# A change to a kernel

A Trainium2 kernel in Tile for eight cores. Each change is traced through the code before it is run; then its result is given, and at the end why.

## The inputs

From the reference program:

~~~python
kernel_name = 'mk_perceiver_d1_seqx_r2_7343de'
~~~

The reference program's inputs, by name, type and shape, before any split over the cores:

~~~text
x: bfloat16 [16, 64, 512]
ctx_1024: bfloat16 [16, 1601, 512]
L0_xattn_Wq: bfloat16 [512, 512]
L0_xattn_bq: bfloat16 [512]
L0_xattn_Wkv: bfloat16 [512, 1024]
L0_xattn_bkv: bfloat16 [1024]
L0_xattn_Wout: bfloat16 [512, 512]
L0_xattn_bout: bfloat16 [512]
L0_attn_Wq: bfloat16 [512, 512]
L0_attn_Wk: bfloat16 [512, 512]
L0_attn_Wv: bfloat16 [512, 512]
L0_attn_Wo: bfloat16 [512, 512]
L0_ffn_w1: bfloat16 [8, 2048, 512]
L0_ffn_w2: bfloat16 [8, 512, 1024]
L0_ffn_router_w: bfloat16 [8, 512]
~~~

## The kernel

This version passes the check below.

~~~python
import concourse.bass as bass
from concourse import mybir
from concourse.masks import make_identity
BF = mybir.dt.bfloat16
F32 = mybir.dt.float32
AF = mybir.ActivationFunctionType
ALU = mybir.AluOpType
AX = mybir.AxisListType
GROUPS = [list(range(8))]
SCALE = 32 ** -0.5
LC = 1601
NJ = 13
def input_shard_spec():
    a = ("core_a", "core_b", "hbm")
    return {
        "x": (a, None, None),
        "ctx_1024": (a, None, None),
        "L0_ffn_w1": (a, None, None),
        "L0_ffn_w2": (a, None, None),
    }
class K:
    pass
def setup(tc, ins, k):
    nc = tc.nc
    w = k.w
    k.x16 = [w.tile([64, 512], BF, name=f"x16_{b}") for b in range(2)]
    for b in range(2):
        nc.scalar.dma_start(out=k.x16[b][:], in_=ins["x"][b])
    k.wkv = w.tile([128, 4, 512, 2], BF, name="wkv")
    nc.sync.dma_start(
        out=k.wkv[:].rearrange("p k c two -> p k (c two)"),
        in_=ins["L0_xattn_Wkv"].rearrange("(k p) c -> p k c", p=128),
    )
    k.wq = w.tile([128, 4, 512], BF, name="wq")
    nc.sync.dma_start(out=k.wq[:], in_=ins["L0_xattn_Wq"].rearrange("(k p) c -> p k c", p=128))
    k.ctxT = []
    for b in range(2):
        row = []
        for c in range(4):
            n = 512 if c < 3 else 80
            row.append(k.cx.tile([128, 4, n], BF, name=f"ctxT{b}_{c}"))
        k.ctxT.append(row)
    def load_ctx(b):
        for c in range(4):
            t0, n = (c * 512, 512) if c < 3 else (LC - 80, 80)
            nc.sync.dma_start_transpose(out=k.ctxT[b][c][:], in_=ins["ctx_1024"][b, t0 : t0 + n, :])
    k.bk = w.tile([128, 4, 2], BF, name="bk")
    nc.scalar.dma_start(out=k.bk[:], in_=ins["L0_xattn_bkv"].rearrange("(g p two) -> p g two", p=128, two=2))
    k.bq = w.tile([1, 512], BF, name="bq")
    nc.scalar.dma_start(out=k.bq[:], in_=ins["L0_xattn_bq"].rearrange("(o c) -> o c", o=1))
    k.bout = w.tile([1, 512], BF, name="bout")
    nc.scalar.dma_start(out=k.bout[:], in_=ins["L0_xattn_bout"].rearrange("(o c) -> o c", o=1))
    k.bkvrow = w.tile([1, 1024], BF, name="bkvrow")
    nc.scalar.dma_start(out=k.bkvrow[:], in_=ins["L0_xattn_bkv"].rearrange("(o c) -> o c", o=1))
    k.rw = w.tile([8, 512], BF, name="rw")
    nc.scalar.dma_start(out=k.rw[:], in_=ins["L0_ffn_router_w"][:, :])
    load_ctx(0)
    k.wo = w.tile([128, 2, 2, 512], BF, name="wout")
    wsrc = ins["L0_xattn_Wout"].rearrange("(g p hh d) c -> g hh p d c", g=2, p=4, hh=2, d=32)
    for g in range(2):
        for hh in range(2):
            for p in range(4):
                nc.scalar.dma_start(out=k.wo[32 * p : 32 * p + 32, g, hh, :], in_=wsrc[g, hh, p])
    load_ctx(1)
    k.lin = {}
    for nm in ("Wq", "Wk", "Wv", "Wo"):
        t = w.tile([128, 4, 512], BF, name="lin" + nm)
        nc.sync.dma_start_transpose(out=t[:], in_=ins["L0_attn_" + nm][:, :])
        k.lin[nm] = t
    k.w1T = w.tile([128, 4, 2048], BF, name="w1T")
    for i in range(4):
        nc.sync.dma_start_transpose(
            out=k.w1T[:, :, i * 512 : (i + 1) * 512], in_=ins["L0_ffn_w1"][0, i * 512 : (i + 1) * 512, :]
        )
    k.w2T = w.tile([128, 8, 512], BF, name="w2T")
    nc.sync.dma_start_transpose(out=k.w2T[:], in_=ins["L0_ffn_w2"][0])
    k.ident = w.tile([128, 128], BF, name="ident")
    make_identity(nc, k.ident[:])
    k.id64 = w.tile([128, 64], BF, name="id64")
    nc.vector.tensor_add(k.id64[:], k.ident[:, 0:64], k.ident[:, 64:128])
    k.ones = w.tile([1, 128], BF, name="ones")
    nc.vector.memset(k.ones[:], 1.0)
    k.onecol = w.tile([128, 1], BF, name="onecol")
    nc.vector.memset(k.onecol[:], 1.0)
    k.hm = w.tile([128, 4], F32, name="hm")
    nc.vector.memset(k.hm[:], 0.0)
    for r in range(4):
        nc.vector.memset(k.hm[32 * r : 32 * r + 32, r : r + 1], 1.0)
    k.nhalf = w.tile([128, 1], F32, name="nhalf")
    nc.vector.memset(k.nhalf[:], -0.5)
    k.wv = w.tile([128, 4, 512], BF, name="wv")
    nc.gpsimd.tensor_copy(k.wv[:], k.wkv[:, :, :, 1])
    k.bk32 = w.tile([128, 4], F32, name="bk32")
    nc.vector.tensor_copy(k.bk32[:], k.bk[:, :, 0])
def layernorm(tc, k, src, out_bf, pool, tag):
    nc = tc.nc
    st = pool.tile([64, nc.vector.BN_STATS_DIM], F32, name="st_" + tag, tag="st")
    nc.vector.bn_stats(st[:], src)
    mv = pool.tile([64, nc.vector.BN_AGGR_DIM], F32, name="mv_" + tag, tag="mv")
    nc.vector.bn_aggr(mv[:], st[:])
    ve = pool.tile([64, 2], F32, name="ve_" + tag, tag="ve")
    nc.vector.tensor_scalar(ve[:, 0:1], mv[:, 1:2], 1e-5, None, op0=ALU.add)
    nc.gpsimd.tensor_tensor(ve[:, 1:2], ve[:, 0:1], k.nhalf[0:64, :], op=ALU.pow)
    nc.vector.tensor_scalar(out_bf, src, mv[:, 0:1], ve[:, 1:2], op0=ALU.subtract, op1=ALU.mult)
def transpose64(tc, k, src, dst, psum):
    nc = tc.nc
    tp = psum.tile([128, 4, 64], BF, name="tp", tag="c")
    for i in range(4):
        nc.tensor.transpose(tp[:, i, :], src[:, i * 128 : (i + 1) * 128], k.ident[0:64, 0:64])
    nc.vector.tensor_copy(dst, tp[:])
def queries(tc, k):
    nc = tc.nc
    k.xnT = k.w.tile([128, 4, 2, 64], BF, name="xn1T")
    for b in range(2):
        xn = k.t.tile([64, 512], BF, name="xn1", tag="xn")
        layernorm(tc, k, k.x16[b][:], xn[:], k.t, f"q{b}")
        transpose64(tc, k, xn, k.xnT[:, :, b, :], k.psM)
    k.QT = k.w.tile([128, 4, 2, 64], BF, name="QT")
    qp = k.psM.tile([128, 4, 128], F32, name="qp", tag="c")
    for g in range(4):
        for kt in range(4):
            nc.tensor.matmul(
                qp[:, g, :],
                lhsT=k.wq[:, kt, g * 128 : (g + 1) * 128],
                rhs=k.xnT[:, kt].rearrange("p b t -> p (b t)"),
                start=(kt == 0),
                stop=False,
            )
        nc.tensor.matmul(qp[:, g, :], lhsT=k.bq[:, g * 128 : (g + 1) * 128], rhs=k.ones[:], start=False, stop=True)
    nc.vector.tensor_copy(k.QT[:].rearrange("p g b t -> p g (b t)"), qp[:])
def residual_bias(tc, k):
    nc = tc.nc
    bvp = k.psM.tile([128, 4], F32, name="bvp", tag="c")
    bvperm = k.t.tile([1, 2, 2, 4, 32], BF, name="bvperm", tag="bvperm")
    nc.vector.tensor_copy(
        bvperm[:].rearrange("o g hh p d -> o g p hh d"),
        k.bkvrow[:].rearrange("o (g p hh d two) -> o g p hh d two", g=2, p=4, hh=2, two=2)[:, :, :, :, :, 1],
    ) if False else None
    src = k.bkvrow[:].rearrange("o (g p hh d two) -> o g p hh d two", g=2, p=4, hh=2, two=2)
    for g in range(2):
        for hh in range(2):
            nc.vector.tensor_copy(bvperm[:, g, hh], src[:, g, :, hh, :, 1])
    for g in range(2):
        for hh in range(2):
            i = g * 2 + hh
            nc.tensor.matmul(
                bvp[:, i : i + 1],
                lhsT=bvperm[:, g, hh].rearrange("o p d -> o (p d)"),
                rhs=k.ones[:, 0:1],
                start=True,
                stop=True,
            )
    bvc = k.w.tile([128, 4, 64], BF, name="bvc")
    nc.vector.tensor_copy(bvc[:], bvp[:].unsqueeze(2).to_broadcast([128, 4, 64]))
    rp = k.psM.tile([64, 512], F32, name="rp", tag="c")
    for i in range(4):
        nc.tensor.matmul(rp[:], lhsT=bvc[:, i, :], rhs=k.wo[:, i // 2, i % 2, :], start=(i == 0), stop=False)
    nc.tensor.matmul(rp[:], lhsT=k.ones[:, 0:64], rhs=k.bout[:], start=False, stop=True)
    k.xres = []
    for b in range(2):
        xr = k.w.tile([64, 512], F32, name=f"xres{b}")
        nc.vector.tensor_add(xr[:], rp[:], k.x16[b][:])
        k.xres.append(xr)
def attention(tc, k, b):
    nc = tc.nc
    KT, V = k.KT[b], k.V[b]
    O = k.psA.tile([128, 8, 33], F32, name=f"O{b}", tag="O")
    def kproj(c):
        src = k.ctxT[b][c]
        s0, n, t0 = (0, 512, c * 512) if c < 3 else (15, 65, 1536)
        for g in range(4):
            p = k.psM.tile([128, 512], F32, name="kp", tag="kv")
            for kt in range(4):
                nc.tensor.matmul(
                    p[:, 0:n],
                    lhsT=k.wkv[:, kt, g * 128 : (g + 1) * 128, 0],
                    rhs=src[:, kt, s0 : s0 + n],
                    start=(kt == 0),
                    stop=(kt == 3),
                )
            nc.vector.tensor_scalar(KT[:, g, t0 : t0 + n], p[:, 0:n], k.bk32[:, g : g + 1], None, op0=ALU.add)
    def vproj(jt):
        c = jt // 4
        s0, n = ((jt % 4) * 128, 128) if jt < 12 else (15, 65)
        src = k.ctxT[b][c]
        p = k.psM.tile([128, 512], F32, name="vp", tag="kv")
        for kt in range(4):
            nc.tensor.matmul(
                p[0:n, :], lhsT=src[:, kt, s0 : s0 + n], rhs=k.wv[:, kt, :], start=(kt == 0), stop=(kt == 3)
            )
        nc.vector.tensor_copy(V[0:n, jt, :, 0:32], p[0:n, :].rearrange("p (h d) -> p h d", d=32))
    def scores(u):
        jts = [2 * u, 2 * u + 1] if u < 6 else [12]
        n = 128 if u < 6 else 65
        m = len(jts)
        S = k.psA.tile([128, 4, 2, 4, 64], F32, name="S", tag="S")
        for ji, jt in enumerate(jts):
            for g in range(4):
                for r in range(4):
                    nc.tensor.matmul(
                        S[0:n, r, ji, g, :],
                        lhsT=KT[32 * r : 32 * r + 32, g, jt * 128 : jt * 128 + n],
                        rhs=k.QT[32 * r : 32 * r + 32, g, b, :],
                        start=True,
                        stop=True,
                    )
        P = k.pp.tile([128, 4, 2, 4, 64], BF, name="P", tag="P")
        nc.scalar.activation(P[0:n, :, 0:m], S[0:n, :, 0:m], AF.Exp, scale=SCALE)
        return P, jts, n
    def pv(P, jts, n):
        for ji, jt in enumerate(jts):
            for g in range(4):
                for r in range(4):
                    hh, p = r % 2, 2 * g + r // 2
                    nc.tensor.matmul(
                        O[64 * hh : 64 * hh + 64, p, :],
                        lhsT=P[0:n, r, ji, g, :],
                        rhs=V[0:n, jt, 4 * g + r, :],
                        start=(jt == 0 and g == 0 and r < 2),
                        stop=(jt == 12 and g == 3 and r >= 2),
                        skip_group_check=True,
                    )
    prev = None
    for c in range(4):
        kproj(c)
        for u in ((2 * c, 2 * c + 1) if c < 3 else (6,)):
            cur = scores(u)
            for jt in cur[1]:
                vproj(jt)
            if prev is not None:
                pv(*prev)
            prev = cur
    pv(*prev)
    ri = k.t.tile([128, 8], F32, name="ri", tag="ri")
    nc.vector.reciprocal(ri[:], O[:, :, 32])
    On = k.t.tile([128, 8, 32], BF, name="On", tag="On")
    nc.vector.tensor_tensor(On[:], O[:, :, 0:32], ri[:].unsqueeze(2).to_broadcast([128, 8, 32]), op=ALU.mult)
    return On
def featuremap(tc, k, src, dst, n, shape, tag):
    nc = tc.nc
    mn = k.t.tile(shape, F32, name="fm_mn" + tag, tag="fm_mn" + tag)
    nc.vector.tensor_scalar(mn[:], src, 0.0, None, op0=ALU.min)
    ex = k.t.tile(shape, F32, name="fm_ex" + tag, tag="fm_ex" + tag)
    nc.scalar.activation(ex[:], mn[:], AF.Exp)
    nc.vector.scalar_tensor_tensor(dst, src, 0.0, ex[:], op0=ALU.max, op1=ALU.add)
def chain(tc, k, b, On):
    nc = tc.nc
    ps = k.psM
    tp = ps.tile([128, 2, 128], BF, name="tpo", tag="c")
    for g in range(2):
        nc.tensor.transpose(tp[:, g, :], On[:, 4 * g : 4 * g + 4, :].rearrange("q p d -> q (p d)"), k.ident[:])
    OT = k.t.tile([128, 2, 128], BF, name="OT", tag="OT")
    nc.vector.tensor_copy(OT[:], tp[:])
    xp = ps.tile([64, 512], F32, name="xp", tag="c")
    for g in range(2):
        for hh in range(2):
            nc.tensor.matmul(
                xp[:],
                lhsT=OT[:, g, 64 * hh : 64 * hh + 64],
                rhs=k.wo[:, g, hh, :],
                start=(g == 0 and hh == 0),
                stop=(g == 1 and hh == 1),
            )
    x1 = k.t.tile([64, 512], F32, name="x1", tag="x1")
    nc.vector.tensor_add(x1[:], xp[:], k.xres[b][:])
    xn = k.t.tile([64, 512], BF, name="xn2", tag="xn")
    layernorm(tc, k, x1[:], xn[:], k.t, f"a{b}")
    xT = k.t.tile([128, 4, 64], BF, name="xn2T", tag="xnT")
    transpose64(tc, k, xn, xT[:], ps)
    kp = ps.tile([64, 512], F32, name="lkp", tag="kv")
    for kt in range(4):
        nc.tensor.matmul(kp[:], lhsT=xT[:, kt, :], rhs=k.lin["Wk"][:, kt, :], start=(kt == 0), stop=(kt == 3))
    kf = k.t.tile([64, 512], BF, name="kf", tag="kf")
    featuremap(tc, k, kp[:], kf[:], 64, [64, 512], "k")
    vp = ps.tile([64, 512], F32, name="lvp", tag="kv")
    for kt in range(4):
        nc.tensor.matmul(vp[:], lhsT=xT[:, kt, :], rhs=k.lin["Wv"][:, kt, :], start=(kt == 0), stop=(kt == 3))
    vb = k.t.tile([64, 512], BF, name="vb", tag="vb")
    nc.scalar.activation(vb[:], vp[:], AF.Copy)
    qp = ps.tile([128, 4, 64], F32, name="lqp", tag="c")
    for g in range(4):
        for kt in range(4):
            nc.tensor.matmul(
                qp[:, g, :],
                lhsT=k.lin["Wq"][:, kt, g * 128 : (g + 1) * 128],
                rhs=xT[:, kt, :],
                start=(kt == 0),
                stop=(kt == 3),
            )
    qf = k.t.tile([128, 4, 64], BF, name="qf", tag="qf")
    featuremap(tc, k, qp[:], qf[:], 128, [128, 4, 64], "q")
    kvp = ps.tile([128, 4, 4, 32], F32, name="kvp", tag="kv")
    ksp = ps.tile([128, 4], F32, name="ksp", tag="kv")
    for g in range(4):
        nc.tensor.matmul(
            kvp[:, g].rearrange("p h d -> p (h d)"),
            lhsT=kf[:, g * 128 : (g + 1) * 128],
            rhs=vb[:, g * 128 : (g + 1) * 128],
            start=True,
            stop=True,
        )
        nc.tensor.matmul(
            ksp[:, g : g + 1], lhsT=kf[:, g * 128 : (g + 1) * 128], rhs=k.onecol[0:64, :], start=True, stop=True
        )
    kvbd = k.t.tile([128, 4, 4, 32], BF, name="kvbd", tag="kvbd")
    hm = k.hm[:].unsqueeze(2).to_broadcast([128, 4, 32])
    for g in range(4):
        nc.vector.tensor_tensor(kvbd[:, g], kvp[:, g], hm, op=ALU.mult)
    ksbd = k.t.tile([128, 4, 4], BF, name="ksbd", tag="ksbd")
    nc.vector.tensor_tensor(
        ksbd[:],
        ksp[:].unsqueeze(2).to_broadcast([128, 4, 4]),
        k.hm[:].unsqueeze(1).to_broadcast([128, 4, 4]),
        op=ALU.mult,
    )
    npm = ps.tile([64, 512], F32, name="npm", tag="kv")
    dpm = ps.tile([64, 16], F32, name="dpm", tag="c")
    for g in range(4):
        nc.tensor.matmul(
            npm[:, g * 128 : (g + 1) * 128],
            lhsT=qf[:, g, :],
            rhs=kvbd[:, g].rearrange("p h d -> p (h d)"),
            start=True,
            stop=True,
        )
        nc.tensor.matmul(dpm[:, g * 4 : g * 4 + 4], lhsT=qf[:, g, :], rhs=ksbd[:, g, :], start=True, stop=True)
    rd = k.t.tile([64, 16], F32, name="rd", tag="rd")
    nc.vector.tensor_scalar(rd[:], dpm[:], 1e-6, None, op0=ALU.add)
    nc.vector.reciprocal(rd[:], rd[:])
    at = k.t.tile([64, 16, 32], BF, name="at", tag="at")
    nc.vector.tensor_tensor(
        at[:],
        npm[:].rearrange("p (h d) -> p h d", d=32),
        rd[:].unsqueeze(2).to_broadcast([64, 16, 32]),
        op=ALU.mult,
    )
    aT = k.t.tile([128, 4, 64], BF, name="aT", tag="xnT")
    transpose64(tc, k, at[:].rearrange("p h d -> p (h d)"), aT[:], ps)
    op = ps.tile([64, 512], F32, name="lop", tag="c")
    for kt in range(4):
        nc.tensor.matmul(op[:], lhsT=aT[:, kt, :], rhs=k.lin["Wo"][:, kt, :], start=(kt == 0), stop=(kt == 3))
    x2 = k.t.tile([64, 512], F32, name="x2", tag="x2")
    nc.vector.tensor_add(x2[:], op[:], x1[:])
    x2b = k.t.tile([64, 512], BF, name="x2b", tag="x2b")
    nc.gpsimd.tensor_copy(x2b[:], x2[:])
    x3 = k.t.tile([64, 512], BF, name="xn3", tag="xn")
    layernorm(tc, k, x2[:], x3[:], k.t, f"f{b}")
    pay = k.w.tile([128, 4, 64], BF, name=f"pay{b}")
    transpose64(tc, k, x3, pay[:], ps)
    xl = ps.tile([128, 256], F32, name="xl", tag="c")
    for hh in range(2):
        nc.tensor.matmul(
            xl[64 * hh : 64 * hh + 64, :],
            lhsT=k.ident[0:64, 0:64],
            rhs=x2b[:, hh * 256 : (hh + 1) * 256],
            start=True,
            stop=True,
        )
    k.x2l[b] = k.w.tile([128, 256], BF, name=f"x2l{b}")
    nc.vector.tensor_copy(k.x2l[b][:], xl[:])
    return pay
def allgather(tc, k, every, mine, pat):
    with tc.collective(replica_groups=GROUPS, shared_outs=[every], sems=1) as cc:
        (r,) = cc.sems
        inc = cc.remote_dma_broadcast_einops(every, mine, remote_sem=r, repeat=pat)
        cc.wait_inc(r, inc, acquire=[every])
def alltoall(tc, k, recv, send, pat):
    with tc.collective(replica_groups=GROUPS, shared_outs=[recv], sems=1) as cc:
        (r,) = cc.sems
        inc = cc.remote_dma_broadcast_einops(recv, send, remote_sem=r, rearrange=pat)
        cc.wait_inc(r, inc, acquire=[recv])
def router(tc, k, b, pay):
    nc = tc.nc
    gp = k.psM.tile([128, 8], F32, name="gp", tag="c")
    for hh in range(2):
        for kt in range(4):
            nc.tensor.matmul(
                gp[64 * hh : 64 * hh + 64, :],
                lhsT=pay[:, kt, :],
                rhs=k.rwT[:, kt, :],
                start=(kt == 0),
                stop=(kt == 3),
            )
    lg = k.t.tile([128, 8], F32, name="lg", tag="lg")
    nc.vector.tensor_copy(lg[:], gp[:])
    mx = k.t.tile([128, 8], F32, name="mx", tag="mx")
    nc.vector.max(mx[:], lg[:])
    sh = k.t.tile([128, 8], F32, name="sh", tag="sh")
    nc.vector.tensor_scalar(sh[:], lg[:], mx[:, 0:1], None, op0=ALU.subtract)
    ex = k.t.tile([128, 8], F32, name="rex", tag="rex")
    sm = k.t.tile([128, 1], F32, name="rsm", tag="rsm")
    nc.scalar.activation(ex[:], sh[:], AF.Exp, accum_out=sm[:])
    nc.vector.reciprocal(sm[:], sm[:])
    cb = k.t.tile([128, 8], F32, name="cb", tag="cb")
    nc.vector.scalar_tensor_tensor(cb[:], lg[:], mx[:, 1:2], ex[:], op0=ALU.is_ge, op1=ALU.mult)
    nc.vector.tensor_scalar(cb[:], cb[:], sm[:, 0:1], 0.5, op0=ALU.mult, op1=ALU.mult)
    D = k.w.tile([128, 8, 64], BF, name=f"D{b}")
    for e in range(8):
        nc.vector.tensor_scalar(D[:, e, :], k.id64[:], cb[:, e : e + 1], None, op0=ALU.mult)
    return D
def ffn(tc, k, b, every):
    nc = tc.nc
    y = k.fy.tile([128, 8, 512], BF, name="y", tag="y")
    for i in range(8):
        gp = k.psF.tile([128, 512], F32, name="gate", tag="g")
        up = k.psF.tile([128, 512], F32, name="up", tag="u")
        for dst, off in ((gp, 0), (up, 1024)):
            for kt in range(4):
                nc.tensor.matmul(
                    dst[:],
                    lhsT=k.w1T[:, kt, off + i * 128 : off + (i + 1) * 128],
                    rhs=every[:, :, kt, :],
                    start=(kt == 0),
                    stop=(kt == 3),
                )
        th = k.fy.tile([128, 512], BF, name="th", tag="th")
        nc.scalar.activation(th[:], gp[:], AF.Tanh, scale=0.5)
        sg = k.fy.tile([128, 512], F32, name="sg", tag="sg")
        nc.vector.scalar_tensor_tensor(sg[:], th[:], 1.0, gp[:], op0=ALU.add, op1=ALU.mult)
        nc.vector.tensor_tensor(y[:, i, :], sg[:], up[:], op=ALU.mult)
    send = k.fy.tile([128, 8, 256], BF, name="ysend", tag="ysend")
    for cp in range(4):
        o2 = k.psM.tile([128, 2, 256], F32, name="o2", tag="kv")
        for ci in range(2):
            c = cp * 2 + ci
            for kt in range(8):
                for hh in range(2):
                    nc.tensor.matmul(
                        o2[64 * hh : 64 * hh + 64, ci, :],
                        lhsT=y[:, kt, c * 64 : (c + 1) * 64],
                        rhs=k.w2T[:, kt, hh * 256 : (hh + 1) * 256],
                        start=(ci == 0 and kt == 0),
                        stop=(ci == 1 and kt == 7),
                        skip_group_check=True,
                    )
        if cp % 2 == 0:
            nc.vector.tensor_copy(send[:, cp * 2 : cp * 2 + 2, :], o2[:])
        else:
            nc.scalar.activation(send[:, cp * 2 : cp * 2 + 2, :], o2[:], AF.Copy)
    return send
def finish(tc, k, b, recv, D, out):
    nc = tc.nc
    fp = k.psM.tile([128, 256], F32, name="fp", tag="c")
    for e in range(8):
        for hh in range(2):
            h0 = 64 * hh
            nc.tensor.matmul(
                fp[h0 : h0 + 64, :],
                lhsT=D[h0 : h0 + 64, e, :],
                rhs=recv[h0 : h0 + 64, e, :],
                start=(e == 0),
                stop=(e == 7),
            )
    fin = k.fy.tile([128, 256], BF, name="fin", tag="fin")
    nc.vector.tensor_add(fin[:], fp[:], k.x2l[b][:])
    fe = k.fy.tile([128, 8, 256], BF, name="fe", tag="fe")
    allgather(tc, k, fe[:], fin[:], "R p f -> S p R f")
    ov = out.rearrange("(R b) t (hh f) -> b hh t R f", b=2, hh=2)
    for hh in range(2):
        eng = nc.sync if hh == 0 else nc.scalar
        eng.dma_start(out=ov[b, hh], in_=fe[64 * hh : 64 * hh + 64])
def kernel(tc, ins, outs):
    nc = tc.nc
    out = outs[0]
    k = K()
    with (
        tc.sbuf_pool(name="w", bufs=1) as w,
        tc.sbuf_pool(name="t", bufs=1) as t,
        tc.psum_pool(name="psM", bufs=1) as psM0,
    ):
        k.w, k.t = w, t
        class PS:
            def tile(self, shape, dt, name, tag):
                return psM0.tile(shape, dt, name=name, tag=tag, bufs=2 if tag == "kv" else 1)
        k.psM = PS()
        k.x2l = [None, None]
        every, D = [], []
        with (
            tc.sbuf_pool(name="cx", bufs=1) as cx,
            tc.psum_pool(name="psA", bufs=1) as psA,
            tc.sbuf_pool(name="pp", bufs=2) as pp,
        ):
            k.cx, k.psA, k.pp = cx, psA, pp
            setup(tc, ins, k)
            rp = k.psM.tile([128, 4, 8], BF, name="rwp", tag="c")
            for kt in range(4):
                nc.tensor.transpose(rp[:, kt, :], k.rw[:, kt * 128 : (kt + 1) * 128], k.ident[0:8, 0:8])
            k.rwT = w.tile([128, 4, 8], BF, name="rwT")
            nc.vector.tensor_copy(k.rwT[:], rp[:])
            queries(tc, k)
            residual_bias(tc, k)
            k.KT = [w.tile([128, 4, LC], BF, name=f"KT{b}") for b in range(2)]
            k.V = [w.tile([128, NJ, 16, 33], BF, name=f"V{b}") for b in range(2)]
            for b in range(2):
                nc.gpsimd.memset(k.V[b][:, :, :, 32], 1.0)
            for b in range(2):
                On = attention(tc, k, b)
                pay = chain(tc, k, b, On)
                ev = w.tile([128, 8, 4, 64], BF, name=f"every{b}")
                allgather(
                    tc, k, ev[:].rearrange("p R k t -> p R (k t)"), pay[:].rearrange("p k t -> p (k t)"), "R p f -> S p R f"
                )
                every.append(ev)
                D.append(router(tc, k, b, pay))
        with tc.psum_pool(name="psF", bufs=2) as psF, tc.sbuf_pool(name="fy", bufs=2) as fy:
            k.psF, k.fy = psF, fy
            for b in range(2):
                send = ffn(tc, k, b, every[b])
                recv = fy.tile([128, 8, 256], BF, name="yrecv", tag="yrecv")
                alltoall(tc, k, recv[:], send[:], "R p S f -> S p R f")
                finish(tc, k, b, recv, D[b], out)
~~~

## The check

Each version is built for the chip and then run in the instruction-level simulator with its race detector on. The run must end, and the outputs must be finite and agree with the reference within bounds. A version can fail by a data race, a semaphore race, a deadlock, NaN or inf, wrong values, a read of memory that it has not written, or a refusal by the build. The simulator fills memory that was never written with NaN and refuses most reads of bytes that still belong to an earlier tile. Tile gives a tile its slot at its first write; tiles of one tag take their slots in the order in which the code first writes them, while other ready work may be reordered; a deadlock over slots is found when the kernel is built. The race detector takes semaphore waits and drains, with what follows from them, as order. Queue order serves between TensorE's matmuls and transposes, except in the row-tile case below; on another engine it does not order a compute instruction's write after an earlier compute instruction's read, whatever the distance. It also counts as data races, when nothing orders them, two engines on one PSUM bank and 32-partition quadrant, reads included; two matmuls from different row tiles of one tiling mode into one bank and quadrant; and two Pool instructions in which different Q7 cores both read or both write the same 16 partitions, the cores being counted from each operand's start partition. A wait on an engine's compute instruction covers its earlier compute instructions. Most reads of SBUF or PSUM bytes last written under another tensor's name are refused, padding included.

## Change 1, to the kernel above

~~~diff
--- before.py
+++ after.py
@@ -1,6 +1,7 @@
+import ml_dtypes
+import numpy as np
 import concourse.bass as bass
 from concourse import mybir
-from concourse.masks import make_identity
 BF = mybir.dt.bfloat16
 F32 = mybir.dt.float32
 AF = mybir.ActivationFunctionType
@@ -10,6 +11,9 @@
 SCALE = 32 ** -0.5
 LC = 1601
 NJ = 13
+CAP = 256
+I16 = mybir.dt.int16
+I32 = mybir.dt.int32
 def input_shard_spec():
     a = ("core_a", "core_b", "hbm")
     return {
@@ -20,19 +24,29 @@
     }
 class K:
     pass
+def constants():
+    p = np.arange(128)
+    cols = {}
+    cols["ident"] = np.eye(128)
+    cols["id64"] = (p[:, None] % 64 == np.arange(64)[None, :]) * 1.0
+    cols["hm"] = (p[:, None] // 32 == np.arange(4)[None, :]) * 1.0
+    cols["tri"] = (p[:, None] < np.arange(128)[None, :] % 64) * 1.0
+    tok = np.zeros((128, 8, 2))
+    tok[:, :, 0] = p[:, None] % 64 + 1
+    tok[:, :, 1] = 64 * np.arange(8)[None, :]
+    cols["tok"] = tok.reshape(128, 16)
+    cols["ones"] = np.ones((128, 128))
+    where, off = {}, 0
+    for n, v in cols.items():
+        where[n] = (off, off + v.shape[1])
+        off += v.shape[1]
+    return np.concatenate(list(cols.values()), axis=1).astype(ml_dtypes.bfloat16), where
 def setup(tc, ins, k):
     nc = tc.nc
     w = k.w
-    k.x16 = [w.tile([64, 512], BF, name=f"x16_{b}") for b in range(2)]
-    for b in range(2):
-        nc.scalar.dma_start(out=k.x16[b][:], in_=ins["x"][b])
+    pid = nc.sync.partition_id()
     k.wkv = w.tile([128, 4, 512, 2], BF, name="wkv")
-    nc.sync.dma_start(
-        out=k.wkv[:].rearrange("p k c two -> p k (c two)"),
-        in_=ins["L0_xattn_Wkv"].rearrange("(k p) c -> p k c", p=128),
-    )
-    k.wq = w.tile([128, 4, 512], BF, name="wq")
-    nc.sync.dma_start(out=k.wq[:], in_=ins["L0_xattn_Wq"].rearrange("(k p) c -> p k c", p=128))
+    wkvs = ins["L0_xattn_Wkv"].rearrange("(k p) c -> p k c", p=128)
     k.ctxT = []
     for b in range(2):
         row = []
@@ -40,10 +54,30 @@
             n = 512 if c < 3 else 80
             row.append(k.cx.tile([128, 4, n], BF, name=f"ctxT{b}_{c}"))
         k.ctxT.append(row)
-    def load_ctx(b):
-        for c in range(4):
-            t0, n = (c * 512, 512) if c < 3 else (LC - 80, 80)
-            nc.sync.dma_start_transpose(out=k.ctxT[b][c][:], in_=ins["ctx_1024"][b, t0 : t0 + n, :])
+    def load_ctx(b, c):
+        t0, n = (c * 512, 512) if c < 3 else (LC - 80, 80)
+        nc.sync.dma_start_transpose(out=k.ctxT[b][c][:], in_=ins["ctx_1024"][b, t0 : t0 + n, :])
+    def load_wkv(g):
+        nc.sync.dma_start(
+            out=k.wkv[:, :, g * 128 : (g + 1) * 128, :].rearrange("p k c two -> p k (c two)"),
+            in_=wkvs[:, :, g * 256 : (g + 1) * 256],
+        )
+    load_wkv(0)
+    load_ctx(0, 0)
+    k.x16 = [w.tile([64, 512], BF, name=f"x16_{b}") for b in range(2)]
+    for b in range(2):
+        nc.scalar.dma_start(out=k.x16[b][:], in_=ins["x"][b])
+    for g in range(1, 4):
+        load_wkv(g)
+    table, where = constants()
+    cst_d = nc.inline_tensor(table, name="cst_table")
+    cst = w.tile([128, table.shape[1]], BF, name="cst")
+    nc.scalar.dma_start(out=cst[:], in_=cst_d[:, :])
+    def const(n):
+        return cst[:, where[n][0] : where[n][1]]
+    k.ident, k.id64, k.hm = const("ident"), const("id64"), const("hm")
+    k.tri, k.ones = const("tri"), const("ones")
+    k.tok = const("tok").rearrange("p (c two) -> p c two", two=2)
     k.bk = w.tile([128, 4, 2], BF, name="bk")
     nc.scalar.dma_start(out=k.bk[:], in_=ins["L0_xattn_bkv"].rearrange("(g p two) -> p g two", p=128, two=2))
     k.bq = w.tile([1, 512], BF, name="bq")
@@ -54,19 +88,28 @@
     nc.scalar.dma_start(out=k.bkvrow[:], in_=ins["L0_xattn_bkv"].rearrange("(o c) -> o c", o=1))
     k.rw = w.tile([8, 512], BF, name="rw")
     nc.scalar.dma_start(out=k.rw[:], in_=ins["L0_ffn_router_w"][:, :])
-    load_ctx(0)
+    k.wq = w.tile([128, 4, 512], BF, name="wq")
+    nc.sync.dma_start(out=k.wq[:], in_=ins["L0_xattn_Wq"].rearrange("(k p) c -> p k c", p=128))
+    eye_d = nc.inline_tensor(np.eye(8).astype(ml_dtypes.bfloat16), name="eye_table")
+    k.mine8 = w.tile([128, 8], BF, name="mine8")
+    nc.sync.dma_start(out=k.mine8[:], in_=eye_d[bass.ds(pid, 1), :].to_broadcast([128, 8]))
+    for c in range(1, 4):
+        load_ctx(0, c)
     k.wo = w.tile([128, 2, 2, 512], BF, name="wout")
     wsrc = ins["L0_xattn_Wout"].rearrange("(g p hh d) c -> g hh p d c", g=2, p=4, hh=2, d=32)
     for g in range(2):
         for hh in range(2):
             for p in range(4):
-                nc.scalar.dma_start(out=k.wo[32 * p : 32 * p + 32, g, hh, :], in_=wsrc[g, hh, p])
-    load_ctx(1)
+                nc.sync.dma_start(out=k.wo[32 * p : 32 * p + 32, g, hh, :], in_=wsrc[g, hh, p])
+    for c in range(2):
+        load_ctx(1, c)
     k.lin = {}
-    for nm in ("Wq", "Wk", "Wv", "Wo"):
+    for nm in ("Wk", "Wv", "Wq", "Wo"):
         t = w.tile([128, 4, 512], BF, name="lin" + nm)
         nc.sync.dma_start_transpose(out=t[:], in_=ins["L0_attn_" + nm][:, :])
         k.lin[nm] = t
+    for c in range(2, 4):
+        load_ctx(1, c)
     k.w1T = w.tile([128, 4, 2048], BF, name="w1T")
     for i in range(4):
         nc.sync.dma_start_transpose(
@@ -74,24 +117,17 @@
         )
     k.w2T = w.tile([128, 8, 512], BF, name="w2T")
     nc.sync.dma_start_transpose(out=k.w2T[:], in_=ins["L0_ffn_w2"][0])
-    k.ident = w.tile([128, 128], BF, name="ident")
-    make_identity(nc, k.ident[:])
-    k.id64 = w.tile([128, 64], BF, name="id64")
-    nc.vector.tensor_add(k.id64[:], k.ident[:, 0:64], k.ident[:, 64:128])
-    k.ones = w.tile([1, 128], BF, name="ones")
-    nc.vector.memset(k.ones[:], 1.0)
-    k.onecol = w.tile([128, 1], BF, name="onecol")
-    nc.vector.memset(k.onecol[:], 1.0)
-    k.hm = w.tile([128, 4], F32, name="hm")
-    nc.vector.memset(k.hm[:], 0.0)
-    for r in range(4):
-        nc.vector.memset(k.hm[32 * r : 32 * r + 32, r : r + 1], 1.0)
+    k.wv = w.tile([128, 4, 512], BF, name="wv")
+    for g in range(4):
+        nc.gpsimd.tensor_copy(k.wv[:, :, g * 128 : (g + 1) * 128], k.wkv[:, :, g * 128 : (g + 1) * 128, 1])
     k.nhalf = w.tile([128, 1], F32, name="nhalf")
-    nc.vector.memset(k.nhalf[:], -0.5)
-    k.wv = w.tile([128, 4, 512], BF, name="wv")
-    nc.gpsimd.tensor_copy(k.wv[:], k.wkv[:, :, :, 1])
+    nc.gpsimd.memset(k.nhalf[:], -0.5)
     k.bk32 = w.tile([128, 4], F32, name="bk32")
     nc.vector.tensor_copy(k.bk32[:], k.bk[:, :, 0])
+    for b in range(2):
+        nc.gpsimd.memset(k.V[b][:, :, :, 32], 1.0)
+    k.iota = w.tile([128, 513], I16, name="iota")
+    nc.gpsimd.iota(k.iota[:], pattern=[[1, 513]], base=0, channel_multiplier=0)
 def layernorm(tc, k, src, out_bf, pool, tag):
     nc = tc.nc
     st = pool.tile([64, nc.vector.BN_STATS_DIM], F32, name="st_" + tag, tag="st")
@@ -126,16 +162,12 @@
                 start=(kt == 0),
                 stop=False,
             )
-        nc.tensor.matmul(qp[:, g, :], lhsT=k.bq[:, g * 128 : (g + 1) * 128], rhs=k.ones[:], start=False, stop=True)
+        nc.tensor.matmul(qp[:, g, :], lhsT=k.bq[:, g * 128 : (g + 1) * 128], rhs=k.ones[0:1, :], start=False, stop=True)
     nc.vector.tensor_copy(k.QT[:].rearrange("p g b t -> p g (b t)"), qp[:])
 def residual_bias(tc, k):
     nc = tc.nc
     bvp = k.psM.tile([128, 4], F32, name="bvp", tag="c")
     bvperm = k.t.tile([1, 2, 2, 4, 32], BF, name="bvperm", tag="bvperm")
-    nc.vector.tensor_copy(
-        bvperm[:].rearrange("o g hh p d -> o g p hh d"),
-        k.bkvrow[:].rearrange("o (g p hh d two) -> o g p hh d two", g=2, p=4, hh=2, two=2)[:, :, :, :, :, 1],
-    ) if False else None
     src = k.bkvrow[:].rearrange("o (g p hh d two) -> o g p hh d two", g=2, p=4, hh=2, two=2)
     for g in range(2):
         for hh in range(2):
@@ -146,7 +178,7 @@
             nc.tensor.matmul(
                 bvp[:, i : i + 1],
                 lhsT=bvperm[:, g, hh].rearrange("o p d -> o (p d)"),
-                rhs=k.ones[:, 0:1],
+                rhs=k.ones[0:1, 0:1],
                 start=True,
                 stop=True,
             )
@@ -155,7 +187,7 @@
     rp = k.psM.tile([64, 512], F32, name="rp", tag="c")
     for i in range(4):
         nc.tensor.matmul(rp[:], lhsT=bvc[:, i, :], rhs=k.wo[:, i // 2, i % 2, :], start=(i == 0), stop=False)
-    nc.tensor.matmul(rp[:], lhsT=k.ones[:, 0:64], rhs=k.bout[:], start=False, stop=True)
+    nc.tensor.matmul(rp[:], lhsT=k.ones[0:1, 0:64], rhs=k.bout[:], start=False, stop=True)
     k.xres = []
     for b in range(2):
         xr = k.w.tile([64, 512], F32, name=f"xres{b}")
@@ -246,9 +278,10 @@
 def chain(tc, k, b, On):
     nc = tc.nc
     ps = k.psM
+    t2 = "c" if b == 0 else "kv"
     tp = ps.tile([128, 2, 128], BF, name="tpo", tag="c")
     for g in range(2):
-        nc.tensor.transpose(tp[:, g, :], On[:, 4 * g : 4 * g + 4, :].rearrange("q p d -> q (p d)"), k.ident[:])
+        nc.tensor.transpose(tp[:, g, :], On[:, 4 * g : 4 * g + 4, :].rearrange("q p d -> q (p d)"), k.ident)
     OT = k.t.tile([128, 2, 128], BF, name="OT", tag="OT")
     nc.vector.tensor_copy(OT[:], tp[:])
     xp = ps.tile([64, 512], F32, name="xp", tag="c")
@@ -267,12 +300,12 @@
     layernorm(tc, k, x1[:], xn[:], k.t, f"a{b}")
     xT = k.t.tile([128, 4, 64], BF, name="xn2T", tag="xnT")
     transpose64(tc, k, xn, xT[:], ps)
-    kp = ps.tile([64, 512], F32, name="lkp", tag="kv")
+    kp = ps.tile([64, 512], F32, name="lkp", tag=t2)
     for kt in range(4):
         nc.tensor.matmul(kp[:], lhsT=xT[:, kt, :], rhs=k.lin["Wk"][:, kt, :], start=(kt == 0), stop=(kt == 3))
     kf = k.t.tile([64, 512], BF, name="kf", tag="kf")
     featuremap(tc, k, kp[:], kf[:], 64, [64, 512], "k")
-    vp = ps.tile([64, 512], F32, name="lvp", tag="kv")
+    vp = ps.tile([64, 512], F32, name="lvp", tag=t2)
     for kt in range(4):
         nc.tensor.matmul(vp[:], lhsT=xT[:, kt, :], rhs=k.lin["Wv"][:, kt, :], start=(kt == 0), stop=(kt == 3))
     vb = k.t.tile([64, 512], BF, name="vb", tag="vb")
@@ -289,8 +322,8 @@
             )
     qf = k.t.tile([128, 4, 64], BF, name="qf", tag="qf")
     featuremap(tc, k, qp[:], qf[:], 128, [128, 4, 64], "q")
-    kvp = ps.tile([128, 4, 4, 32], F32, name="kvp", tag="kv")
-    ksp = ps.tile([128, 4], F32, name="ksp", tag="kv")
+    kvp = ps.tile([128, 4, 4, 32], F32, name="kvp", tag=t2)
+    ksp = ps.tile([128, 4], F32, name="ksp", tag=t2)
     for g in range(4):
         nc.tensor.matmul(
             kvp[:, g].rearrange("p h d -> p (h d)"),
@@ -300,20 +333,20 @@
             stop=True,
         )
         nc.tensor.matmul(
-            ksp[:, g : g + 1], lhsT=kf[:, g * 128 : (g + 1) * 128], rhs=k.onecol[0:64, :], start=True, stop=True
+            ksp[:, g : g + 1], lhsT=kf[:, g * 128 : (g + 1) * 128], rhs=k.ones[0:64, 0:1], start=True, stop=True
         )
     kvbd = k.t.tile([128, 4, 4, 32], BF, name="kvbd", tag="kvbd")
-    hm = k.hm[:].unsqueeze(2).to_broadcast([128, 4, 32])
+    hm = k.hm.unsqueeze(2).to_broadcast([128, 4, 32])
     for g in range(4):
         nc.vector.tensor_tensor(kvbd[:, g], kvp[:, g], hm, op=ALU.mult)
     ksbd = k.t.tile([128, 4, 4], BF, name="ksbd", tag="ksbd")
     nc.vector.tensor_tensor(
         ksbd[:],
         ksp[:].unsqueeze(2).to_broadcast([128, 4, 4]),
-        k.hm[:].unsqueeze(1).to_broadcast([128, 4, 4]),
+        k.hm.unsqueeze(1).to_broadcast([128, 4, 4]),
         op=ALU.mult,
     )
-    npm = ps.tile([64, 512], F32, name="npm", tag="kv")
+    npm = ps.tile([64, 512], F32, name="npm", tag=t2)
     dpm = ps.tile([64, 16], F32, name="dpm", tag="c")
     for g in range(4):
         nc.tensor.matmul(
@@ -345,20 +378,26 @@
     nc.gpsimd.tensor_copy(x2b[:], x2[:])
     x3 = k.t.tile([64, 512], BF, name="xn3", tag="xn")
     layernorm(tc, k, x2[:], x3[:], k.t, f"f{b}")
-    pay = k.w.tile([128, 4, 64], BF, name=f"pay{b}")
-    transpose64(tc, k, x3, pay[:], ps)
-    xl = ps.tile([128, 256], F32, name="xl", tag="c")
-    for hh in range(2):
-        nc.tensor.matmul(
-            xl[64 * hh : 64 * hh + 64, :],
-            lhsT=k.ident[0:64, 0:64],
-            rhs=x2b[:, hh * 256 : (hh + 1) * 256],
-            start=True,
-            stop=True,
-        )
-    k.x2l[b] = k.w.tile([128, 256], BF, name=f"x2l{b}")
-    nc.vector.tensor_copy(k.x2l[b][:], xl[:])
-    return pay
+    x3T = k.t.tile([128, 4, 64], BF, name="xn3T", tag="xnT")
+    transpose64(tc, k, x3, x3T[:], ps)
+    pay = k.w.tile([128, 264], BF, name=f"pay{b}")
+    sel, ex, sm = router(tc, k, x3T, pay[:, 256:264])
+    for dst, src in ((pay[:, 0:256], x3), (None, x2b)):
+        xl = ps.tile([128, 256], F32, name="xl", tag="c")
+        for hh in range(2):
+            nc.tensor.matmul(
+                xl[64 * hh : 64 * hh + 64, :],
+                lhsT=k.ident[0:64, 0:64],
+                rhs=src[:, hh * 256 : (hh + 1) * 256],
+                start=True,
+                stop=True,
+            )
+        if dst is None:
+            k.x2l[b] = k.w.tile([128, 256], BF, name=f"x2l{b}")
+            nc.vector.tensor_copy(k.x2l[b][:], xl[:])
+        else:
+            nc.vector.tensor_copy(dst, xl[:])
+    return pay, (sel, ex, sm)
 def allgather(tc, k, every, mine, pat):
     with tc.collective(replica_groups=GROUPS, shared_outs=[every], sems=1) as cc:
         (r,) = cc.sems
@@ -369,14 +408,14 @@
         (r,) = cc.sems
         inc = cc.remote_dma_broadcast_einops(recv, send, remote_sem=r, rearrange=pat)
         cc.wait_inc(r, inc, acquire=[recv])
-def router(tc, k, b, pay):
+def router(tc, k, xT, sel):
     nc = tc.nc
     gp = k.psM.tile([128, 8], F32, name="gp", tag="c")
     for hh in range(2):
         for kt in range(4):
             nc.tensor.matmul(
                 gp[64 * hh : 64 * hh + 64, :],
-                lhsT=pay[:, kt, :],
+                lhsT=xT[:, kt, :],
                 rhs=k.rwT[:, kt, :],
                 start=(kt == 0),
                 stop=(kt == 3),
@@ -385,58 +424,146 @@
     nc.vector.tensor_copy(lg[:], gp[:])
     mx = k.t.tile([128, 8], F32, name="mx", tag="mx")
     nc.vector.max(mx[:], lg[:])
+    nc.vector.tensor_scalar(sel, lg[:], mx[:, 1:2], None, op0=ALU.is_ge)
     sh = k.t.tile([128, 8], F32, name="sh", tag="sh")
     nc.vector.tensor_scalar(sh[:], lg[:], mx[:, 0:1], None, op0=ALU.subtract)
     ex = k.t.tile([128, 8], F32, name="rex", tag="rex")
     sm = k.t.tile([128, 1], F32, name="rsm", tag="rsm")
     nc.scalar.activation(ex[:], sh[:], AF.Exp, accum_out=sm[:])
+    return sel, ex, sm
+def combine_weights(tc, k, b, route):
+    nc = tc.nc
+    sel, ex, sm = route
     nc.vector.reciprocal(sm[:], sm[:])
     cb = k.t.tile([128, 8], F32, name="cb", tag="cb")
-    nc.vector.scalar_tensor_tensor(cb[:], lg[:], mx[:, 1:2], ex[:], op0=ALU.is_ge, op1=ALU.mult)
+    nc.vector.tensor_tensor(cb[:], sel, ex[:], op=ALU.mult)
     nc.vector.tensor_scalar(cb[:], cb[:], sm[:, 0:1], 0.5, op0=ALU.mult, op1=ALU.mult)
     D = k.w.tile([128, 8, 64], BF, name=f"D{b}")
     for e in range(8):
-        nc.vector.tensor_scalar(D[:, e, :], k.id64[:], cb[:, e : e + 1], None, op0=ALU.mult)
+        nc.gpsimd.tensor_scalar(D[:, e, :], k.id64, cb[:, e : e + 1], None, op0=ALU.mult)
     return D
-def ffn(tc, k, b, every):
-    nc = tc.nc
-    y = k.fy.tile([128, 8, 512], BF, name="y", tag="y")
+def positions(tc, k, b, ev):
+    nc = tc.nc
+    f = k.f1
+    tmp = f.tile([128, 8, 8], BF, name="seltmp", tag="seltmp")
+    nc.vector.tensor_tensor(
+        tmp[:], ev[:, :, 256:264], k.mine8[:].unsqueeze(1).to_broadcast([128, 8, 8]), op=ALU.mult
+    )
+    mn = f.tile([128, 8], F32, name="mine", tag="mine")
+    nc.vector.tensor_reduce(mn[:], tmp[:], axis=AX.X, op=ALU.add)
+    mb = f.tile([128, 2, 8], BF, name="mineb", tag="mineb")
+    nc.vector.tensor_copy(mb[:, 0, :], mn[:])
+    inc = f.tile([128, 8], F32, name="minc", tag="minc")
+    nc.vector.tensor_tensor_scan(inc[:], k.ones[:, 0:8], mn[:], 0.0, op0=ALU.mult, op1=ALU.add)
+    nc.vector.tensor_tensor(mb[:, 1, :], inc[:], mn[:], op=ALU.subtract)
+    pp = k.psM.tile([128, 16], F32, name="posp", tag="c")
+    nc.tensor.matmul(pp[:, 0:8], lhsT=k.tri[0:64, :], rhs=mb[0:64, 0, :], start=True, stop=False)
+    nc.tensor.matmul(pp[:, 0:8], lhsT=k.ones[0:64, :], rhs=mb[0:64, 1, :], start=False, stop=True)
+    for j in range(2):
+        nc.tensor.matmul(pp[:, 8:16], lhsT=k.ones[0:64, :], rhs=mb[0:64, j, :], start=(j == 0), stop=(j == 1))
+    pos = f.tile([128, 8], F32, name="pos", tag="pos")
+    nc.vector.scalar_tensor_tensor(pos[:], mn[:], 4096.0, pp[:, 0:8], op0=ALU.mult, op1=ALU.add)
+    nc.vector.tensor_scalar(pos[:], pos[:], -4096.0, None, op0=ALU.add)
+    cnt = f.tile([1, 1], I32, name="cnt", tag="cnt")
+    nc.vector.tensor_copy(cnt[:], pp[0:1, 15:16])
+    return pos, cnt
+def expert(tc, k, b, ev, pos, s0):
+    nc = tc.nc
+    f = k.f2
+    oh = f.tile([128, 8, CAP], BF, name="oh", tag="oh")
+    for c in range(8):
+        nc.vector.tensor_scalar(
+            oh[:, c, :], k.iota[:, s0 : s0 + CAP], pos[:, c : c + 1], None, op0=ALU.is_equal
+        )
+    xs = k.f2.tile([128, 2, 2, CAP], BF, name="xs", tag="xs")
+    gx = [k.psF.tile([128, 2, CAP], F32, name=f"gx{dh}", tag="gu"[dh]) for dh in range(2)]
+    for dt in range(2):
+        for c in range(8):
+            for dh in range(2):
+                h0 = 64 * dh
+                nc.tensor.matmul(
+                    gx[dh][:, dt, :],
+                    lhsT=ev[h0 : h0 + 64, c, dt * 128 : (dt + 1) * 128],
+                    rhs=oh[h0 : h0 + 64, c, :],
+                    start=(c == 0),
+                    stop=(c == 7),
+                )
+    nc.vector.tensor_copy(xs[:, 0], gx[0][:])
+    nc.scalar.activation(xs[:, 1], gx[1][:], AF.Copy)
+    ns = CAP // 128
+    tp = k.psM.tile([128, ns, 2], F32, name="tokp", tag="c")
+    for st in range(ns):
+        for c in range(8):
+            nc.tensor.matmul(
+                tp[:, st, :],
+                lhsT=oh[0:64, c, st * 128 : (st + 1) * 128],
+                rhs=k.tok[0:64, c, :],
+                start=(c == 0),
+                stop=(c == 7),
+            )
+    tk = f.tile([128, ns], F32, name="tk", tag="tk")
+    nc.vector.tensor_reduce(tk[:], tp[:], axis=AX.X, op=ALU.add)
+    oht = f.tile([128, ns, 512], BF, name="oht", tag="oht", bufs=1)
+    for st in range(ns):
+        nc.vector.tensor_scalar(oht[:, st, :], k.iota[:, 1:513], tk[:, st : st + 1], None, op0=ALU.is_equal)
+    y = f.tile([128, 8, CAP], BF, name="y", tag="y")
     for i in range(8):
-        gp = k.psF.tile([128, 512], F32, name="gate", tag="g")
-        up = k.psF.tile([128, 512], F32, name="up", tag="u")
+        gp = k.psF.tile([128, CAP], F32, name="gate", tag="g")
+        up = k.psF.tile([128, CAP], F32, name="up", tag="u")
         for dst, off in ((gp, 0), (up, 1024)):
             for kt in range(4):
                 nc.tensor.matmul(
                     dst[:],
                     lhsT=k.w1T[:, kt, off + i * 128 : off + (i + 1) * 128],
-                    rhs=every[:, :, kt, :],
+                    rhs=xs[:, kt // 2, kt % 2, :],
                     start=(kt == 0),
                     stop=(kt == 3),
                 )
-        th = k.fy.tile([128, 512], BF, name="th", tag="th")
+        th = f.tile([128, CAP], BF, name="th", tag="th")
         nc.scalar.activation(th[:], gp[:], AF.Tanh, scale=0.5)
-        sg = k.fy.tile([128, 512], F32, name="sg", tag="sg")
+        sg = f.tile([128, CAP], F32, name="sg", tag="sg")
         nc.vector.scalar_tensor_tensor(sg[:], th[:], 1.0, gp[:], op0=ALU.add, op1=ALU.mult)
         nc.vector.tensor_tensor(y[:, i, :], sg[:], up[:], op=ALU.mult)
-    send = k.fy.tile([128, 8, 256], BF, name="ysend", tag="ysend")
+    yo = f.tile([128, ns, 512], BF, name="yo", tag="yo", bufs=1)
+    for st in range(ns):
+        o2 = k.psM.tile([128, 512], F32, name="o2", tag="kv")
+        for kt in range(8):
+            nc.tensor.matmul(
+                o2[:],
+                lhsT=y[:, kt, st * 128 : (st + 1) * 128],
+                rhs=k.w2T[:, kt, :],
+                start=(kt == 0),
+                stop=(kt == 7),
+            )
+        nc.vector.tensor_copy(yo[:, st, :], o2[:])
     for cp in range(4):
-        o2 = k.psM.tile([128, 2, 256], F32, name="o2", tag="kv")
+        z = k.psM.tile([128, 2, 256], F32, name="z", tag="kv")
         for ci in range(2):
             c = cp * 2 + ci
-            for kt in range(8):
+            for st in range(ns):
                 for hh in range(2):
                     nc.tensor.matmul(
-                        o2[64 * hh : 64 * hh + 64, ci, :],
-                        lhsT=y[:, kt, c * 64 : (c + 1) * 64],
-                        rhs=k.w2T[:, kt, hh * 256 : (hh + 1) * 256],
-                        start=(ci == 0 and kt == 0),
-                        stop=(ci == 1 and kt == 7),
-                        skip_group_check=True,
+                        z[64 * hh : 64 * hh + 64, ci, :],
+                        lhsT=oht[:, st, c * 64 : (c + 1) * 64],
+                        rhs=yo[:, st, hh * 256 : (hh + 1) * 256],
+                        start=(st == 0),
+                        stop=(st == ns - 1),
                     )
+        yield cp, z
+def ffn(tc, k, b, ev, pos, cnt):
+    nc = tc.nc
+    send = k.fy.tile([128, 8, 256], BF, name="ysend", tag="ysend", bufs=1)
+    for cp, z in expert(tc, k, b, ev, pos, 0):
         if cp % 2 == 0:
-            nc.vector.tensor_copy(send[:, cp * 2 : cp * 2 + 2, :], o2[:])
+            nc.vector.tensor_copy(send[:, cp * 2 : cp * 2 + 2, :], z[:])
         else:
-            nc.scalar.activation(send[:, cp * 2 : cp * 2 + 2, :], o2[:], AF.Copy)
+            nc.scalar.activation(send[:, cp * 2 : cp * 2 + 2, :], z[:], AF.Copy)
+    n = nc.values_load(cnt[0:1, 0:1], min_val=0, max_val=512)
+    with tc.If(n > CAP):
+        for cp, z in expert(tc, k, b, ev, pos, CAP):
+            nc.vector.tensor_tensor(
+                send[:, cp * 2 : cp * 2 + 2, :], z[:], send[:, cp * 2 : cp * 2 + 2, :], op=ALU.add
+            )
     return send
 def finish(tc, k, b, recv, D, out):
     nc = tc.nc
@@ -453,7 +580,7 @@
             )
     fin = k.fy.tile([128, 256], BF, name="fin", tag="fin")
     nc.vector.tensor_add(fin[:], fp[:], k.x2l[b][:])
-    fe = k.fy.tile([128, 8, 256], BF, name="fe", tag="fe")
+    fe = k.fy.tile([128, 8, 256], BF, name="fe", tag="fe", bufs=1)
     allgather(tc, k, fe[:], fin[:], "R p f -> S p R f")
     ov = out.rearrange("(R b) t (hh f) -> b hh t R f", b=2, hh=2)
     for hh in range(2):
@@ -474,7 +601,9 @@
                 return psM0.tile(shape, dt, name=name, tag=tag, bufs=2 if tag == "kv" else 1)
         k.psM = PS()
         k.x2l = [None, None]
-        every, D = [], []
+        k.KT = [w.tile([128, 4, LC], BF, name=f"KT{b}") for b in range(2)]
+        k.V = [w.tile([128, NJ, 16, 33], BF, name=f"V{b}") for b in range(2)]
+        evs, routes = [], []
         with (
             tc.sbuf_pool(name="cx", bufs=1) as cx,
             tc.psum_pool(name="psA", bufs=1) as psA,
@@ -489,23 +618,22 @@
             nc.vector.tensor_copy(k.rwT[:], rp[:])
             queries(tc, k)
             residual_bias(tc, k)
-            k.KT = [w.tile([128, 4, LC], BF, name=f"KT{b}") for b in range(2)]
-            k.V = [w.tile([128, NJ, 16, 33], BF, name=f"V{b}") for b in range(2)]
-            for b in range(2):
-                nc.gpsimd.memset(k.V[b][:, :, :, 32], 1.0)
             for b in range(2):
                 On = attention(tc, k, b)
-                pay = chain(tc, k, b, On)
-                ev = w.tile([128, 8, 4, 64], BF, name=f"every{b}")
-                allgather(
-                    tc, k, ev[:].rearrange("p R k t -> p R (k t)"), pay[:].rearrange("p k t -> p (k t)"), "R p f -> S p R f"
-                )
-                every.append(ev)
-                D.append(router(tc, k, b, pay))
-        with tc.psum_pool(name="psF", bufs=2) as psF, tc.sbuf_pool(name="fy", bufs=2) as fy:
-            k.psF, k.fy = psF, fy
+                pay, route = chain(tc, k, b, On)
+                ev = w.tile([128, 8, 264], BF, name=f"ev{b}")
+                allgather(tc, k, ev[:], pay[:], "R p f -> S p R f")
+                evs.append(ev)
+                routes.append(combine_weights(tc, k, b, route))
+        with (
+            tc.psum_pool(name="psF", bufs=2) as psF,
+            tc.sbuf_pool(name="fy", bufs=2) as fy,
+            tc.sbuf_pool(name="f1", bufs=2) as f1,
+        ):
+            k.psF, k.fy, k.f1, k.f2 = psF, fy, f1, fy
+            pc = [positions(tc, k, b, evs[b]) for b in range(2)]
             for b in range(2):
-                send = ffn(tc, k, b, every[b])
-                recv = fy.tile([128, 8, 256], BF, name="yrecv", tag="yrecv")
+                send = ffn(tc, k, b, evs[b], *pc[b])
+                recv = fy.tile([128, 8, 256], BF, name="yrecv", tag="yrecv", bufs=1)
                 alltoall(tc, k, recv[:], send[:], "R p S f -> S p R f")
-                finish(tc, k, b, recv, D[b], out)
+                finish(tc, k, b, recv, routes[b], out)
~~~

### Trace

1. The diff, in its order.
- Header: numpy and ml_dtypes come in, `make_identity` goes; `CAP = 256`, I16 and I32 are added, and `constants()` builds a 468-column table.
- `setup`: loads are reordered, Wkv is split into four, `cst`, `mine8` and `iota` are new, the `V` ones-column memset moves here, and `wv` is copied in four pieces.
- `queries` and `residual_bias`: `k.ones` is now a [128,128] view cut to row 0.
- `chain`: `t2 = "c" if b == 0 else "kv"` becomes the PSUM tag of `lkp`, `lvp`, `kvp`, `ksp` and `npm`; the router runs inside it; `pay` becomes [128,264].
- `router` is split and `combine_weights` is new, with the D products on Pool.
- `positions`, `expert` and `ffn`: token gathering by one-hot matmuls, with a conditional second pass.
- `finish` and `kernel`: `bufs=1` on `fe` and `yrecv`, pool `f1`, `KT` and `V` allocated earlier.

2. Constants. The columns are ident 128, id64 64, hm 4, tri 128, tok 16, ones 128, in all 468. The largest value is 64*7 = 448, which has three significant bits, so bf16 holds it. `cst` is written whole by one DMA before any view is read. Matmul operands `k.ones[0:1, :]` and `k.bq` both start at partition 0. Closed.

3. `setup` order. `k.V` and `k.KT` are now made in `kernel` before `setup`, so `nc.gpsimd.memset(k.V[b][:, :, :, 32], 1.0)` has a tile. `wv` piece g reads `wkv` columns g*128..g*128+127, written by `load_wkv(g)` from source columns g*256..g*256+255, as (c two). The match is exact. All DMA transposes stay on `nc.sync`, so there is one transposing stream, which is what the Trainium skill's DMA page asks for. `mine8` broadcasts row `pid` of an 8x8 identity over 128 partitions. Closed.

4. `chain`, tag `c`. The PSUM wrapper is unchanged: `bufs=2 if tag == "kv" else 1`. Tag "c" therefore owns one slot. For b = 0, `t2` is "c". Does each retagged tile release that slot before the next tile must be written?
- `lkp`: four matmuls, then `featuremap` reads it twice (the min, then the `scalar_tensor_tensor`). Neither read needs another PSUM tile. It frees.
- `lvp`: four matmuls, one ACT copy to `vb`. It frees.
- `lqp`: sixteen matmuls, then `featuremap`. It frees.

5. `kvp` and `ksp`, both "c" for b = 0. The code writes `kvp[:, 0]`, then `ksp[:, 0:1]`, then `kvp[:, 1]`. `kvp` takes the slot at its first write; `ksp` must wait for its release. Can `kvp` finish without `ksp`? Its matmuls g = 1..3 read only `kf` and `vb`, and its readers `nc.vector.tensor_tensor(kvbd[:, g], kvp[:, g], hm, op=ALU.mult)` read only `kvp` and `hm`. Other ready work may be reordered, so these can run ahead of the waiting `ksp` matmul. After the fourth `kvbd` product the slot is free, `ksp` is written, and `ksbd` reads it. This pair is serialised but has no cycle.

6. `npm` and `dpm`. `npm = ps.tile([64, 512], F32, name="npm", tag=t2)` is "c" for b = 0, and `dpm = ps.tile([64, 16], F32, name="dpm", tag="c")` is "c" always. At g = 0 the code writes `npm[:, 0:128]` first and `dpm[:, 0:4]` second. First writes within one tag follow code order, so `npm` takes the slot once `ksp` has let it go. Its four matmuls need only `qf` and `kvbd`, and all can run.
What ends `npm`'s life? Its only reader is `nc.vector.tensor_tensor(at[:], npm[:]..., rd[:]...)`. That operand `rd` comes from `nc.vector.tensor_scalar(rd[:], dpm[:], 1e-6, ...)` and the reciprocal after it. `rd` thus needs `dpm` written, and `dpm`'s first matmul needs the slot held by `npm`.
The chain closes: `dpm` waits for the release of `npm`, that release waits for `at`, `at` waits for `rd`, `rd` waits for `dpm`.

7. Is there an escape from that cycle? Reordering as in step 5 cannot help, because the last reader of `npm` itself depends on `dpm`. Writing `dpm` first would open it, since `rd` would copy it out, but `npm`'s first write precedes in the code. A second slot would open it too, but only "kv" has two. In the version before, `npm` was "kv" and `dpm` was "c", so each had its own slot. For b = 1, `t2` is "kv" and that separation returns. The fault therefore lies in the first pass, b = 0, on every core, whatever the data.

8. Could the build refuse earlier for space? SBUF per partition:
- `w`: about 143,000 bytes (w1T 16,384, the four `lin` 16,384, KT 25,616, V 27,456, wkv and w2T 8,192 each, the two `ev` 8,448, the rest smaller).
- `t`: about 19,600.
- Last phase: `fy` is oh 8,192 + xs 4,096 + oht 2,048 + y 8,192 + tk 64 + th 1,024 + sg 2,048 + yo 2,048 + ysend 4,096 + yrecv 4,096 + fin 1,024 + fe 4,096 = 41,024, and `f1` is under 1,000.
The total is near 204,500 against about 212,800 usable, so about 8 KiB remain. In the first phase `cx` 25,856 and `pp` 8,192 make about 196,600. No refusal for space.

9. `positions`. `tri[p, m]` is 1 where p < m % 64, so the first matmul counts earlier tokens of the same core; the ones matmul adds the totals of earlier cores from the exclusive scan. Column 15 of `pp` is the whole count. The group on columns 8:16 starts only after 0:8 has ended, so clearing the bank's written bits harms nothing. An unselected token gets its position minus 4096, always negative, which matches no iota entry. Correct.

10. `expert`. `gx[0]` and `gx[1]` come from row tiles 0 and 64 but lie under different tags, "g" and "u", thus in different banks; that meets the PSUM page's warning about row tiles. `gx` is 2*256*4 = 2,048 bytes, one bank. Feature order dh*256 + dt*128 matches `xs[:, kt // 2, kt % 2, :]`. `tk` is token + 1, and `k.iota[:, 1:513]` compares with it; an empty slot gives 0 and matches none. In `z`, each ci group ends before the next one starts. No fault seen.

11. Router split. `sel`, `ex` and `sm` are written in `chain` and read in `combine_weights` before the next batch's tiles of those tags. `pay[:, 256:264]` is only read while the gather sends it. The Pool products read SBUF only. Closed.

12. Weighing. The cycle of step 6 is certain: two live tiles of the one-slot tag "c", the older of which can be released only after the younger has been read. It depends neither on routing counts nor on timing, and it concerns slots, which the build resolves before any value is computed. Nothing else found competes with it. The forecast is a deadlock found at build, in `chain` for b = 0, with `dpm` waiting for `npm`'s slot.

Verdict before the run: it deadlocks (chance of passing: 4 in 100).

### Result

The version deadlocked.

~~~text
concourse.bass_interp.DeadlockException: Deadlock detected!
Tile dpm_990 (needed by I-992, InstMatmult from kernel.py::359) is waiting for a slot of tag 'c' of pool 'psM' (bufs=1); all of that tag's slots are held by npm_989.
If the tiles on a line above must be live at the same time, raise bufs= for their tag or give some of them another tag.
Core 0, ins I-994, InstMatmult from kernel.py::359 deadlocked waiting for instruction I-992, InstMatmult from kernel.py::359 to start in instruction I-994
Core 0, ins I-996, InstMatmult from kernel.py::359 deadlocked waiting for instruction I-992, InstMatmult from kernel.py::359 to start in instruction I-996
Core 0, ins I-1000, InstTensorScalarPtr from kernel.py::361 deadlocked waiting for instruction I-996, InstMatmult from kernel.py::359 to complete in instruction I-1000
Core 0, ins I-1000, InstTensorScalarPtr from kernel.py::361 deadlocked waiting for instruction I-998, InstMatmult from kernel.py::359 to complete in instruction I-1000
Core 0, ins I-1000, InstTensorScalarPtr from kernel.py::361 deadlocked waiting for instruction I-994, InstMatmult fr
~~~

## Trying a fix

Step 6 found it. The message's waiting `dpm_990`, first written by I-992, is `dpm`; the holder `npm_989` of tag 'c' (bufs=1) is `npm`. In the order written their lives overlap, so `npm` gets another slot in batch 0; "kv" has two. The other `t2` tiles can release theirs.

~~~diff
--- before.py
+++ after.py
@@ -347,5 +347,5 @@
         op=ALU.mult,
     )
-    npm = ps.tile([64, 512], F32, name="npm", tag=t2)
+    npm = ps.tile([64, 512], F32, name="npm", tag="kv")
     dpm = ps.tile([64, 16], F32, name="dpm", tag="c")
     for g in range(4):
~~~

With `npm` under "kv", `dpm` gets the "c" slot once `ksp` is read, `rd` is formed and `at` releases `npm`. The PSUM total stays the same. In batch 0 `npm` follows the last projection tiles and precedes those of batch 1, none of which it needs, so no new cycle arises. The remaining risk is a hidden fault in the untried routing, the conditional second pass, or the collectives over one-slot buffers. Chance of passing: 82 in 100.

The patched version passed the check.

The pass confirms that giving batch 0's `npm` and `dpm` separate slots removes the deadlock; the patched version was not run on a chip. It does not show that the conditional second pass was entered. The patch cures the fault and leaves the other retags in place. It gives up part of the change: `npm` again shares "kv" with the projections, so a projection tile of batch 1 may have to wait for its slot.

## Why change 1 failed

The deciding rule is Tile's slot rule, confirmed by the message: a slot is taken at first write, in code order within a tag, as stated with the check, and freed after the tile's last access, here its last reader. A one-slot tag cannot hold a tile whose last reader depends on a later tile of that tag. In the passing kernel `npm` was "kv", apart from `dpm`.

On a chip. The build stops while the instructions are being ordered, so no program exists and nothing reaches a chip.

The trace in hindsight. The forecast was right, and by the right cause. Step 6 decided it, finding the pair and the direction of the wait; step 7 ruled out reordering as an escape.

Step 8's "`t`: about 19,600" holds as an estimate: the [64, 512] F32 tiles `x1`, `x2`, `fm_mnk` and `fm_exk` take 8,192 bytes, the eleven larger BF tiles, seven of 1,024 and four of 512 bytes, take 9,216, the two `q` feature-map tiles take 2,048, and the small tiles, a few hundred bytes in all, bring it to roughly 19,900. Its conclusion, that space does not refuse the build, is supported by the patched version's pass.

Step 5's finding that `kvp` and `ksp` only serialise is borne out: the patched version leaves both under `t2` and builds. The results of steps 9 and 10 are supported by that pass for the first pass over the slots; whether the conditional one was entered is not shown.

To carry over. When a PSUM tile is retagged onto a tag with one slot, check whether its last reader needs, through other tiles, a later tile of the same tag; if so, it deadlocks as written, and two cures are to write and consume that later tile first, or to give the two separate slots, by another tag or a larger `bufs=`. A tag with more slots fails in the same way once all of them are held by tiles that wait like this.
